# A change to a kernel

A Trainium2 kernel in Tile for eight cores. Each change is traced through the code before it is run; then its result is given, and at the end why.

## The inputs

From the reference program:

~~~python
kernel_name = 'mk_adaln_d1_jaxref_r8_ba6dca'
~~~

The reference program's inputs, by name, type and shape, before any split over the cores:

~~~text
L0_attn_x: bfloat16 [4, 512, 256]
L0_attn_W_in: bfloat16 [256, 256]
L0_attn_W_gate: bfloat16 [1024, 256]
L0_attn_b_gate: bfloat16 [1024]
L0_attn_rms_w: bfloat16 [64]
L0_attn_W_out: bfloat16 [256, 256]
L0_ffn_gate_w: bfloat16 [16, 256]
L0_ffn_w1: bfloat16 [16, 352, 256]
L0_ffn_w2: bfloat16 [16, 256, 176]
L0_ffn_shared_w1: bfloat16 [704, 256]
L0_ffn_shared_w2: bfloat16 [256, 352]
L0_c: bfloat16 [4, 256]
L0_wmod: bfloat16 [256, 1536]
~~~

## The kernel

This version passes the check below.

~~~python
import concourse.bass as bass
from concourse import mybir
from concourse.libnrt import PhysicalAddress
from concourse.replica_groups import get_dma_mask_from_physical
BF = mybir.dt.bfloat16
F32 = mybir.dt.float32
ACT = mybir.ActivationFunctionType
OP = mybir.AluOpType
ENG = mybir.EngineType
B_AXES = ("core_a", "core_b")
def input_shard_spec():
    return {
        "L0_attn_x": (B_AXES, None, None),
        "L0_c": (B_AXES, None),
    }
def kernel(tc, ins, outs):
    nc = tc.nc
    with (
        tc.tile_pool(name="sb", bufs=1) as sb,
        tc.tile_pool(name="wk", bufs=4) as wk,
        tc.tile_pool(name="dr", bufs=1, space=bass.MemoryType.DRAM) as dr,
        tc.tile_pool(name="ps", bufs=6, space=bass.MemoryType.PSUM) as ps,
        tc.tile_pool(name="acc", bufs=1, space=bass.MemoryType.PSUM) as accp,
    ):
        with tc.manual_schedule(engines={ENG.PE, ENG.Activation, ENG.DVE, ENG.Pool, ENG.SP}):
            body(tc, nc, ins, outs, sb, wk, dr, ps, accp)
def body(tc, nc, ins, outs, sb, wk, dr, ps, accp):
    V, S, G, T = nc.vector, nc.scalar, nc.gpsimd, nc.tensor
    x = ins["L0_attn_x"]
    w1 = ins["L0_ffn_w1"]
    w2 = ins["L0_ffn_w2"]
    wmod = ins["L0_wmod"]
    out = outs[0].rearrange("b s f -> (b s) f")
    def bank(name, dt=F32):
        return ps.tile([128, 512 if dt == F32 else 1024], dt, name=name, tag="b")
    zer = sb.tile([128, 512], BF, name="zer")
    V.memset(zer[:], 0.0)
    rows = sb.tile([8, 128], BF, name="rows")
    rmr = sb.tile([1, 128], BF, name="rmr")
    eps6 = sb.tile([128, 1], F32, name="eps6")
    V.memset(eps6[:], 1e-6)
    mhalf = sb.tile([128, 4], F32, name="mhalf")
    V.memset(mhalf[:], -0.5)
    hsel = sb.tile([128, 2], BF, name="hsel")
    V.memset(hsel[:], 0.0)
    V.memset(hsel[0:64, 0:1], 1.0 / 64)
    V.memset(hsel[64:128, 1:2], 1.0 / 64)
    half_v = V.partition_id() % 2
    own_v = bass.ds(half_v * 256, 256)
    own_vt = [bass.ds(half_v * 256 + t * 128, 128) for t in range(2)]
    own_t = nc.tensor.partition_id() % 2
    ident = sb.tile([128, 128], BF, name="ident")
    G.memset(ident[:], 1.0)
    G.affine_select(ident[:], ident[:], pattern=[[-1, 128]], compare_op=OP.is_equal, fill=0.0, base=0, channel_multiplier=1)
    py = [accp.tile([128, 512], F32, name=f"py{t}") for t in range(2)]
    idle = [py[1]]
    def warm(n, w=256):
        for _ in range(n):
            T.matmul(idle[0][:, 0:w], zer[:, 0:128], zer[:, 0:w], start=True, stop=True)
    xt = sb.tile([128, 4, 256], BF, name="xt")
    xf = x.rearrange("b s f -> (b s) f")
    nc.sync.dma_start(xt[:, 0:2, :], xf[0:256, :].rearrange("(t p) f -> p t f", p=128))
    S.dma_start(xt[:, 2:4, :], xf[256:512, :].rearrange("(t p) f -> p t f", p=128))
    crow = sb.tile([2, 128], BF, name="crow")
    G.dma_start(crow[:], ins["L0_c"].rearrange("b (k p) -> (b k) p", p=128))
    win = sb.tile([128, 2, 256], BF, name="win")
    wm = sb.tile([128, 2, 1536], BF, name="wm")
    wmr = wmod.rearrange("(k p) n -> p k n", p=128)
    S.dma_start(win[:], ins["L0_attn_W_in"].rearrange("(k p) n -> p k n", p=128))
    S.dma_start(wm[:, :, 0:512], wmr[:, :, 0:512])
    b4 = ins["L0_attn_b_gate"].rearrange("(hf h2 t d) -> hf t h2 d", hf=2, h2=2, t=4)
    for hf in range(2):
        G.dma_start(rows[hf * 4:hf * 4 + 4, :].rearrange("t (h d) -> t h d", h=2), b4[hf])
    G.dma_start(rmr[:].rearrange("o (h d) -> o h d", h=2),
                ins["L0_attn_rms_w"].rearrange("(o d) -> o d", o=1).unsqueeze(1).to_broadcast([1, 2, 64]))
    wgT = sb.tile([128, 2, 1024], BF, name="wgT")
    for hf in range(2):
        nc.sync.dma_start_transpose(wgT[:, :, hf * 512:(hf + 1) * 512], ins["L0_attn_W_gate"][hf * 512:(hf + 1) * 512, :])
    gwT = sb.tile([128, 2, 16], BF, name="gwT")
    won = sb.tile([128, 2, 256], BF, name="won")
    nc.sync.dma_start(wm[:, :, 512:1536], wmr[:, :, 512:1536])
    nc.sync.dma_start(won[:], ins["L0_attn_W_out"].rearrange("(k p) n -> p k n", p=128))
    nc.sync.dma_start_transpose(gwT[:], ins["L0_ffn_gate_w"][:, :])
    sw1T = sb.tile([128, 2, 704], BF, name="sw1T")
    w2f = w2.rearrange("e h i -> (e h) i")
    sw2 = ins["L0_ffn_shared_w2"]
    w2T = sb.tile([128, 16, 256], BF, name="w2T")
    w2tn = sb.tile([128, 2, 16, 48], BF, name="w2tn")
    w2t = sb.tile([128, 6, 256], BF, name="w2t")
    sw2T = sb.tile([128, 3, 256], BF, name="sw2T")
    for k in range(2):
        nc.sync.dma_start(w2tn[:, k], w2.rearrange("e (k p) i -> p k e i", p=128)[:, k, :, 128:176])
    w1f = w1.rearrange("e o h -> (e o) h")
    w1T = [sb.tile([128, 2, 4, 352], BF, name=f"w1T{j}") for j in range(4)]
    for j in range(4):
        nc.sync.dma_start_transpose(
            w1T[j][:].rearrange("p k e o -> p k (e o)"), w1f[j * 1408:(j + 1) * 1408, :])
    nc.sync.dma_start_transpose(sw1T[:], ins["L0_ffn_shared_w1"][:, :])
    nc.sync.dma_start_transpose(sw2T[:, 2, :], sw2[:, 224:352])
    for j in range(2):
        nc.sync.dma_start_transpose(
            w2T[:, 8 * j:8 * j + 8, :].rearrange("p e h -> p (e h)"), w2f[j * 2048:(j + 1) * 2048, 0:128])
    st = sb.tile([128, 4, 6], F32, name="st")
    mv = sb.tile([128, 4, 2], F32, name="mv")
    ve1 = sb.tile([128, 4], F32, name="ve1")
    rs1 = sb.tile([128, 4], F32, name="rs1")
    wup = sb.tile([128, 1], F32, name="wup")
    S.activation(wup[:], eps6[:], ACT.Tanh)
    own_s = bass.ds((S.partition_id() % 2) * 256, 256)
    xm = sb.tile([128, 4, 256], BF, name="xm")
    dg1 = [sb.tile([128, 128], BF, name=f"dg1{t}") for t in range(4)]
    def stats1(tt):
        ts = (2 * tt, 2 * tt + 1)
        sl = slice(2 * tt, 2 * tt + 2)
        for t in ts:
            V.bn_stats(st[:, t, :], xt[:, t, :])
        for t in ts:
            V.bn_aggr(mv[:, t, :], st[:, t, :])
        V.tensor_scalar(ve1[:, sl], mv[:, sl, 1], 1e-5, None, op0=OP.add)
        G.tensor_tensor(rs1[:, sl], ve1[:, sl], mhalf[:, 0:2], op=OP.pow)
    def center_s(t):
        S.activation(xm[:, t, :], xt[:, t, :], ACT.Identity, bias=mv[:, t, 0:1], scale=-1.0)
    def diag1(tt):
        for t in (2 * tt, 2 * tt + 1):
            V.tensor_scalar(dg1[t][:], ident[:], rs1[:, t:t + 1], -1.0, op0=OP.mult, op1=OP.mult)
    warm(10)
    pcr = bank("pcr", BF)
    T.transpose(pcr[:, 0:2], crow[:], ident[0:2, 0:2])
    stats1(0)
    th = sb.tile([128, 2], F32, name="th")
    scl = sb.tile([128, 2], BF, name="scl")
    center_s(0)
    center_s(1)
    S.activation(th[:], pcr[:, 0:2], ACT.Tanh, scale=0.5)
    stats1(1)
    V.scalar_tensor_tensor(scl[:], th[:], 1.0, pcr[:, 0:2], op0=OP.add, op1=OP.mult)
    diag1(0)
    V.tensor_scalar(xm[:, 3, :], xt[:, 3, :], mv[:, 3, 0:1], -1.0, op0=OP.subtract, op1=OP.mult)
    center_s(2)
    wgi = [sb.tile([128, 2, 512], BF, name=f"wgi{i}") for i in range(2)]
    def fuse(hf, m, p, ks=(0, 1)):
        for k in ks:
            T.matmul(p[:], win[:, k, m * 128:(m + 1) * 128],
                     wgT[:, k, hf * 512:(hf + 1) * 512].rearrange("p (h2 t d) -> p t h2 d", h2=2, t=4),
                     start=(k == 0), stop=(k == 1))
        return p
    md = sb.tile([128, 12], F32, name="md")
    hT = sb.tile([128, 2, 512], BF, name="hT")
    rms = sb.tile([128, 1], F32, name="rms")
    bg = sb.tile([128, 2, 4], F32, name="bg")
    bgh = sb.tile([128, 2, 4], F32, name="bgh")
    pt = [[bank("pt") for _ in range(2)] for _ in range(2)]
    def tr1(tt):
        for k in range(2):
            for t in range(2):
                q = 2 * tt + t
                T.matmul(pt[tt][k][:, t * 128:(t + 1) * 128], xm[:, q, k * 128:(k + 1) * 128], dg1[q][:], start=True, stop=True)
    def mod1_v(tt):
        V.tensor_scalar(hT[:, 0, tt * 256:tt * 256 + 256], pt[tt][0][:, 0:256], md[:, 2:3], md[:, 0:1], op0=OP.mult, op1=OP.add)
    def mod1_s(tt):
        S.activation(hT[:, 1, tt * 256:tt * 256 + 256], pt[tt][1][:, 0:256], ACT.Identity, bias=md[:, 1:2], scale=md[:, 3:4])
    f00 = fuse(0, 0, py[0])
    S.copy(wgi[0][:, 0, :], f00[:])
    pm = bank("pm")
    for j in range(4):
        for k in range(2):
            T.matmul(pm[:, j:j + 1], wm[:, k, j * 128:(j + 1) * 128], scl[:, k:k + 1], start=(k == 0), stop=(k == 1))
    V.tensor_scalar(md[:, 0:2], pm[:, 0:2], 0.5, None, op0=OP.mult)
    V.tensor_scalar(md[:, 2:4], pm[:, 2:4], 0.5, 1.0, op0=OP.mult, op1=OP.add)
    tr1(0)
    f01 = fuse(0, 1, bank("pwg"))
    diag1(1)
    mod1_s(0)
    S.copy(wgi[0][:, 1, 0:256], f01[:, 0:256])
    mod1_v(0)
    tr1(1)
    T.transpose(pm[:, 0:4].bitcast(BF), rows[:], ident[0:8, 0:8])
    f1 = [fuse(1, 0, py[1])]
    mod1_s(1)
    mod1_v(1)
    V.tensor_scalar(bgh[:].rearrange("p hf t -> p (hf t)"), pm[:, 0:4].bitcast(BF), 0.5, None, op0=OP.mult)
    V.tensor_copy(bg[:].rearrange("p hf t -> p (hf t)"), pm[:, 0:4].bitcast(BF))
    V.tensor_copy(wgi[0][:, 1, 256:512], f01[:, 256:512])
    def gate(hf, t, sl, n):
        pg = bank("pg")
        for k in range(2):
            T.matmul(pg[:, 0:n], wgi[hf][:, k, t * 128:(t + 1) * 128], hT[:, k, sl], start=(k == 0), stop=(k == 1))
        return pg
    ft = [sb.tile([128, 512], F32, name=f"ft{h}") for h in range(2)]
    it = [sb.tile([128, 512], BF, name=f"it{h}") for h in range(2)]
    ct = [sb.tile([128, 512], BF, name=f"ct{h}") for h in range(2)]
    ic = [sb.tile([128, 512], BF, name=f"ic{h}") for h in range(2)]
    cc = [sb.tile([128, 512], F32, name=f"cc{h}") for h in range(2)]
    ot = [sb.tile([128, 256], BF, name=f"ot{h}") for h in range(2)]
    full, lo, hi = slice(0, 512), slice(0, 256), slice(256, 512)
    def f_gate(hf, sl):
        n = sl.stop - sl.start
        pf = gate(hf, 1, sl, n)
        S.activation(ft[hf][:, sl], pf[:, 0:n], ACT.Tanh, bias=bgh[:, hf, 1:2], scale=0.5)
    def i_gate(hf):
        G.tensor_scalar(ft[hf][:], ft[hf][:], 0.5, 0.5, op0=OP.mult, op1=OP.add)
        pi = gate(hf, 0, full, 512)
        S.activation(it[hf][:], pi[:], ACT.Exp, bias=bg[:, hf, 0:1])
    def c_gate(hf, sl):
        n = sl.stop - sl.start
        pc = gate(hf, 3, sl, n)
        S.activation(ct[hf][:, sl], pc[:, 0:n], ACT.Tanh, bias=bg[:, hf, 3:4])
    def scan_in(hf, sl):
        V.tensor_tensor(ic[hf][:, sl], it[hf][:, sl], ct[hf][:, sl], op=OP.mult)
    def scan(hf, sl):
        V.tensor_tensor_scan(cc[hf][:, sl], ft[hf][:, sl], ic[hf][:, sl],
                             cc[hf][:, 255:256] if sl.start else 0.0, op0=OP.mult, op1=OP.add)
    f_gate(0, lo)
    f1.append(fuse(1, 1, bank("pwg"), (0,)))
    f_gate(0, hi)
    i_gate(0)
    fuse(1, 1, f1[1], (1,))
    c_gate(0, full)
    for m in range(2):
        V.tensor_copy(wgi[1][:, m, :], f1[m][:])
    scan_in(0, full)
    scan(0, full)
    f_gate(1, full)
    i_gate(1)
    c_gate(1, full)
    scan_in(1, full)
    scan(1, full)
    pm2 = bank("pm2")
    for i, j in enumerate((4, 5, 10, 11, 6, 7, 8, 9)):
        for k in range(2):
            T.matmul(pm2[:, i:i + 1], wm[:, k, j * 128:(j + 1) * 128], scl[:, k:k + 1], start=(k == 0), stop=(k == 1))
    prm = bank("prm", BF)
    T.transpose(prm[:, 0:1], rmr[:], ident[0:1, 0:1])
    S.activation(md[:, 4:10], pm2[:, 0:6], ACT.Copy, scale=0.5)
    S.activation(md[:, 10:12], pm2[:, 6:8], ACT.Copy, scale=0.5, bias=1.0)
    gg = sb.tile([128, 6], F32, name="gg")
    sg = sb.tile([128, 4], F32, name="sg")
    G.tensor_scalar(sg[:], md[:, 4:8], 0.0, 0.5, op0=OP.is_ge, op1=OP.subtract)
    G.tensor_tensor(gg[:, 0:4], md[:, 4:8], sg[:], op=OP.mult)
    G.tensor_scalar(gg[:, 0:4], gg[:, 0:4], 0.125, 4.0, op0=OP.max, op1=OP.mult)
    G.tensor_tensor(gg[:, 0:4], gg[:, 0:4], sg[:], op=OP.mult)
    wos = sb.tile([128, 2, 256], BF, name="wos")
    woT = sb.tile([128, 2, 256], BF, name="woT")
    sq = [sb.tile([128, 256], BF, name=f"sq{h}") for h in range(2)]
    vv = [sb.tile([128, 4], F32, name=f"vv{h}") for h in range(2)]
    rsc = [sb.tile([128, 4], BF, name=f"rsc{h}") for h in range(2)]
    hh = sb.tile([128, 2, 256], BF, name="hh")
    pos = []
    def ogate(hf, po):
        S.activation(ot[hf][:], po[:, 0:256], ACT.Tanh, bias=bgh[:, hf, 2:3], scale=0.5)
    def meansq(hf):
        p = bank("pms")
        for t in range(2):
            T.matmul(p[:, t * 2:t * 2 + 2], sq[hf][:, t * 128:(t + 1) * 128], hsel[:], start=True, stop=True)
        return p
    def spread(hf, t, p):
        for h2 in range(2):
            T.matmul(p[h2 * 64:h2 * 64 + 64, 0:128],
                     rsc[hf][:, t * 2 + h2:t * 2 + h2 + 1].to_broadcast([128, 64]), ident[:], start=True, stop=True)
    cn = [[sb.tile([128, 128], F32, name=f"cn{h}{t}") for t in range(2)] for h in range(2)]
    tn = [[sb.tile([128, 128], BF, name=f"tn{h}{t}") for t in range(2)] for h in range(2)]
    def normed(hf, t, p):
        V.tensor_tensor(cn[hf][t][:], cc[hf][:, own_vt[t]], p[:, 0:128], op=OP.mult)
        S.activation(tn[hf][t][:], cn[hf][t][:], ACT.Tanh, scale=rms[:])
    def gated(hf, t):
        tl = slice(t * 128, (t + 1) * 128)
        V.tensor_tensor(hh[:, hf, tl], ot[hf][:, tl], tn[hf][t][:], op=OP.mult)
    S.activation(sq[0][:], cc[0][:, own_s], ACT.Square)
    po = [gate(hf, 2, bass.ds(own_t * 256, 256), 256) for hf in range(2)]
    ogate(0, po[0])
    ms0 = meansq(0)
    S.activation(vv[0][:], ms0[:, 0:4], ACT.Identity, bias=eps6[:])
    G.tensor_tensor(rsc[0][:], vv[0][:], mhalf[:], op=OP.pow)
    ogate(1, po[1])
    w2tv = w2tn[:].rearrange("p k e (q c) -> p k (e q) c", q=8)
    for c0, nch in ((0, 4), (4, 2)):
        p = bank("pw2", BF)
        for c in range(c0, c0 + nch):
            for k in range(2):
                o_ = (c - c0) * 256 + k * 128
                T.transpose(p[:, o_:o_ + 128], w2tv[:, k, :, c], ident[:])
        S.copy(w2t[:, c0:c0 + nch, :].rearrange("p c h -> p (c h)"), p[:, 0:256 * nch])
    V.tensor_tensor(sq[1][:], cc[1][:, own_v], cc[1][:, own_v], op=OP.mult)
    V.tensor_copy(rms[:], prm[:, 0:1])
    ms1 = meansq(1)
    pr = [bank("pr") for t in range(2)]
    for t in range(2):
        spread(0, t, pr[t])
    def w_out(d):
        V.tensor_scalar(wos[:, d, :], won[:, d, :], gg[:, d:d + 1], 0.5, op0=OP.mult, op1=OP.mult)
    w_out(0)
    V.tensor_scalar(vv[1][:], ms1[:, 0:4], 1e-6, None, op0=OP.add)
    for t in range(2):
        G.tensor_tensor(rsc[1][:, 2 * t:2 * t + 2], vv[1][:, 2 * t:2 * t + 2], mhalf[:, 0:2], op=OP.pow)
    w_out(1)
    V.reciprocal(gg[:, 4:6], gg[:, 2:4])
    pw = bank("pw", BF)
    for c in range(2):
        for d in range(2):
            T.transpose(pw[:, c * 256 + d * 128:c * 256 + (d + 1) * 128], wos[:, d, c * 128:(c + 1) * 128], ident[:])
    S.copy(woT[:, 0, :], pw[:, 0:256])
    for hf in range(2):
        V.tensor_scalar(ot[hf][:], ot[hf][:], 1.0, None, op0=OP.add)
    for t in range(2):
        normed(0, t, pr[t])
    px = py
    for t in range(2):
        T.matmul(px[t][:, 0:256], ident[:], xt[:, bass.ds(own_t * 2 + t, 1), :].squeeze(1), start=True, stop=False)
    for t in range(2):
        spread(1, t, pr[t])
    pt2 = [[bank("pt2") for _ in range(2)] for _ in range(2)]
    pl = bank("pl")
    idle[0] = pl
    normed(1, 0, pr[0])
    S.copy(woT[:, 1, :], pw[:, 256:512])
    gated(0, 0)
    gated(0, 1)
    warm(1, 128)
    for t in range(2):
        T.matmul(px[t][:, 0:256], hh[:, 0, t * 128:(t + 1) * 128], woT[:, 0, :], start=False, stop=False)
    warm(1, 128)
    normed(1, 1, pr[1])
    gated(1, 0)
    gated(1, 1)
    grd = dr.tile([2, 2, 128], F32, name="grd")
    gbr = sb.tile([128, 2, 256], F32, name="gbr")
    G.dma_start(grd[:].rearrange("a k p -> p (a k)"), gg[:, 2:6])
    S.activation(wup[:], eps6[:], ACT.Silu)
    w1t = sb.tile([128, 2, 2, 16, 48], BF, name="w1t")
    def w1_tail(j):
        for k in range(2):
            G.tensor_copy(w1t[:, k, :, 4 * j:4 * j + 4, :],
                          w1T[j][:, k].rearrange("p e (u o) -> p u e o", u=2)[:, :, :, 128:176])
    w1_tail(0)
    w1_tail(1)
    x2 = sb.tile([128, 2, 256], F32, name="x2")
    h2T = sb.tile([128, 2, 256], BF, name="h2T")
    st2 = sb.tile([128, 2, 6], F32, name="st2")
    mv2 = sb.tile([128, 2, 2], F32, name="mv2")
    ve2 = sb.tile([128, 2], F32, name="ve2")
    rs2 = sb.tile([128, 2], F32, name="rs2")
    xn2 = sb.tile([128, 2, 256], BF, name="xn2")
    dg = [sb.tile([128, 128], BF, name=f"dg{t}") for t in range(2)]
    for t in range(2):
        if t:
            warm(1)
        T.matmul(px[t][:, 0:256], hh[:, 1, t * 128:(t + 1) * 128], woT[:, 1, :], start=False, stop=True)
    def ve2_(t):
        V.tensor_scalar(ve2[:, t:t + 1], mv2[:, t, 1:2], 1e-5, None, op0=OP.add)
        G.tensor_tensor(rs2[:, t:t + 1], ve2[:, t:t + 1], mhalf[:, t:t + 1], op=OP.pow)
    def aggr2(t):
        V.bn_aggr(mv2[:, t, :], st2[:, t, :])
        S.activation(xn2[:, t, :], px[t][:, 0:256], ACT.Identity, bias=mv2[:, t, 0:1], scale=-1.0)
    V.bn_stats(st2[:, 0, :], px[0][:, 0:256])
    aggr2(0)
    V.bn_stats(st2[:, 1, :], px[1][:, 0:256])
    ve2_(0)
    aggr2(1)
    ve2_(1)
    G.dma_start(gbr[:].rearrange("p a h -> p (a h)"),
                grd[:].rearrange("a k p -> (a k p)").unsqueeze(0).to_broadcast([128, 512]))
    warm(9)
    for t in range(2):
        tl = slice(t * 128, (t + 1) * 128)
        V.tensor_scalar(dg[t][:], ident[:], rs2[:, t:t + 1], -1.0, op0=OP.mult, op1=OP.mult)
        if t:
            warm(1)
        for k in range(2):
            T.matmul(pt2[t][k][:, 0:128], xn2[:, t, k * 128:(k + 1) * 128], dg[t][:], start=True, stop=True)
    for t in range(2):
        tl = slice(t * 128, (t + 1) * 128)
        V.tensor_scalar(h2T[:, 0, tl], pt2[t][0][:, 0:128], md[:, 10:11], md[:, 8:9], op0=OP.mult, op1=OP.add)
        S.activation(h2T[:, 1, tl], pt2[t][1][:, 0:128], ACT.Identity, bias=md[:, 9:10], scale=md[:, 11:12])
    for t in range(2):
        S.copy(x2[:, t, :], px[t][:, 0:256])
    w1_tail(2)
    w1_tail(3)
    xh = sb.tile([128, 256], BF, name="xh")
    w1tv = w1t[:].rearrange("p k u e (q c) -> p k u (e q) c", q=8)
    G.memset(sw2T[0:32, 2, :], 0.0)
    units = ([("e", e) for e in range(6)] + [("t", c) for c in range(6)] + [("s", 0), ("s", 128)]
             + [("e", e) for e in range(6, 16)] + [("s", 224)])
    groups = [units[u:u + 2] for u in range(0, 25, 2)]
    u_of = {un: i for i, un in enumerate(units)}
    mm = sb.tile([128, 25, 256], BF, name="mm")
    CB = sb.tile([128, 16, 256], BF, name="CB")
    CBt = sb.tile([128, 256], BF, name="CBt")
    def lhs(kind, c, k, up):
        if kind == "s":
            return sw1T[:, k, up * 352 + c:up * 352 + c + 128]
        if kind == "e":
            return w1T[c // 4][:, k, c % 4, up * 176:up * 176 + 128]
        return w1tv[:, k, up, :, c]
    acts = {}
    def open_group(g):
        acts[g] = (bank("pg1"), bank("pu1"))
    def products(g, up, ts=slice(0, 256)):
        p = acts[g][up]
        for i, (kind, c) in enumerate(groups[g]):
            for k in range(2):
                T.matmul(p[:, i * 256 + ts.start:i * 256 + ts.stop], lhs(kind, c, k, up), h2T[:, k, ts], start=(k == 0), stop=(k == 1))
    def gate_half(g):
        n = 256 * len(groups[g])
        pg, pu = acts[g]
        sl_ = wk.tile([128, 512], BF, name="sl")
        S.activation(sl_[:, 0:n], pg[:, 0:n], ACT.Silu)
        if g in (2, 4, 6, 8, 10):
            us = wk.tile([128, 512], BF, name="us")
            S.copy(us[:, 0:n], pu[:, 0:n])
            pu = us
        acts[g] = (sl_, pu)
    def first(g, between=None):
        open_group(g)
        products(g, 0)
        if between:
            between()
        products(g, 1)
        gate_half(g)
    def glu(g):
        grp = groups[g]
        u0, n = u_of[grp[0]], 256 * len(grp)
        sl_, pu = acts.pop(g)
        V.tensor_tensor(mm[:, u0:u0 + len(grp), :].rearrange("p c t -> p (c t)"), pu[:, 0:n], sl_[:, 0:n], op=OP.mult)
    def weigh(g, eng=V):
        grp = groups[g]
        u0 = u_of[grp[0]]
        kind, c0 = grp[0]
        if kind == "e":
            eng.tensor_tensor(mm[:, u0:u0 + 2, :], mm[:, u0:u0 + 2, :], CB[:, c0:c0 + 2, :], op=OP.mult)
        elif kind == "t":
            V.tensor_tensor(mm[:, u0:u0 + 2, :], mm[:, u0:u0 + 2, :], CBt[:].unsqueeze(1).to_broadcast([128, 2, 256]), op=OP.mult)
    def rhs2(u):
        kind, c = units[u]
        if kind == "s":
            return sw2T[:, {0: 0, 128: 1, 224: 2}[c], :]
        return w2T[:, c, :] if kind == "e" else w2t[:, c, :]
    parts = [(t, slice(a, b)) for t, cols in ((0, (0, 128, 256)), (1, (0, 64, 128, 192, 256))) for a, b in zip(cols, cols[1:])]
    pys = {}
    def second(i, us):
        t, cs = parts[i]
        for u in us:
            T.matmul(pys[i][:, cs], mm[:, u, t * 128:(t + 1) * 128], rhs2(u)[:, cs], start=(u == 6), stop=(u == 24))
    def of(*gs):
        return [u_of[un] for g in gs for un in groups[g]]
    lasts = ([("e", e) for e in range(10, 14)], [("e", 14), ("e", 15), ("s", 224)])
    us_last = [[u_of[un] for un in grp] for grp in lasts]
    def last_first(t, j):
        tl = slice(t * 128, (t + 1) * 128)
        pg, pu = bank("pg1"), bank("pu1")
        for up, p in enumerate((pg, pu)):
            for i, (kind, c) in enumerate(lasts[j]):
                for k in range(2):
                    T.matmul(p[:, i * 128:(i + 1) * 128], lhs(kind, c, k, up), h2T[:, k, tl], start=(k == 0), stop=(k == 1))
        n = 128 * len(lasts[j])
        sl_ = wk.tile([128, 512], BF, name="sl")
        S.activation(sl_[:, 0:n], pg[:, 0:n], ACT.Silu)
        if j == 0:
            us = wk.tile([128, 512], BF, name="us")
            S.copy(us[:, 0:n], pu[:, 0:n])
            pu = us
        acts[t, j] = (sl_, pu)
    def last_glu(t, j):
        tl = slice(t * 128, (t + 1) * 128)
        u0, m = us_last[j][0], len(lasts[j])
        sl_, pu = acts.pop((t, j))
        V.tensor_tensor(mm[:, u0:u0 + m, tl], pu[:, 0:m * 128].rearrange("p (c t) -> p c t", c=m),
                        sl_[:, 0:m * 128].rearrange("p (c t) -> p c t", c=m), op=OP.mult)
    def last_weigh(t, j):
        tl = slice(t * 128, (t + 1) * 128)
        u0, e0, m = us_last[j][0], lasts[j][0][1], 4 - 2 * j
        V.tensor_tensor(mm[:, u0:u0 + m, tl], mm[:, u0:u0 + m, tl], CB[:, e0:e0 + m, tl], op=OP.mult)
    ls = sb.tile([128, 2, 16], F32, name="ls")
    m8 = sb.tile([128, 2, 8], F32, name="m8")
    nm = sb.tile([128, 2], F32, name="nm")
    tz = sb.tile([128, 2, 16], F32, name="tz")
    den = sb.tile([128, 2, 16], F32, name="den")
    ex = sb.tile([128, 2, 16], F32, name="ex")
    sm = sb.tile([128, 2], F32, name="sm")
    cmb = sb.tile([128, 2, 16], BF, name="cmb")
    cmx = sb.tile([128, 2, 16, 8], BF, name="cmx")
    cbT = sb.tile([16, 256], BF, name="cbT")
    cbd = dr.tile([16, 256], BF, name="cbd")
    pct = []
    def logits():
        for t in range(2):
            for k in range(2):
                T.matmul(pl[:, t * 16:(t + 1) * 16], h2T[:, k, t * 128:(t + 1) * 128], gwT[:, k, :], start=(k == 0), stop=(k == 1))
        V.tensor_copy(ls[:].rearrange("p t e -> p (t e)"), pl[:, 0:32])
        for t in range(2):
            V.max(m8[:, t, :], ls[:, t, :])
        V.tensor_scalar(nm[:], m8[:, :, 0], -0.5, None, op0=OP.mult)
        for t in range(2):
            S.activation(tz[:, t, :], ls[:, t, :], ACT.Tanh, bias=nm[:, t:t + 1], scale=0.5)
    def combine_rows():
        pct.append(bank("pct"))
        for t in range(2):
            T.matmul(pct[0][0:16, t * 128:(t + 1) * 128], cmb[:, t, :], ident[:], start=True, stop=True)
    t0, t1 = slice(0, 128), slice(128, 256)
    open_group(0)
    open_group(1)
    products(0, 0, t0)
    products(0, 1, t0)
    products(1, 0, t0)
    logits()
    products(0, 0, t1)
    products(0, 1, t1)
    gate_half(0)
    V.tensor_scalar(den[:], tz[:], -1.0, 1.0, op0=OP.mult, op1=OP.add)
    V.reciprocal(den[:], den[:])
    glu(0)
    products(1, 0, t1)
    products(1, 1)
    gate_half(1)
    for t in range(2):
        V.scalar_tensor_tensor(ex[:, t, :], tz[:, t, :], 1.0, den[:, t, :], op0=OP.add, op1=OP.mult, accum_out=sm[:, t:t + 1])
    V.reciprocal(sm[:], sm[:])
    glu(1)
    first(2)
    for t in range(2):
        V.tensor_scalar(ex[:, t, :], ex[:, t, :], sm[:, t:t + 1], None, op0=OP.mult)
    for t in range(2):
        V.scalar_tensor_tensor(cmb[:, t, :], ls[:, t, :], m8[:, t, 5:6], ex[:, t, :], op0=OP.is_ge, op1=OP.mult)
    glu(2)
    first(3)
    glu(3)
    first(4)
    combine_rows()
    V.tensor_copy(cbT[:], pct[0][0:16, 0:256])
    nc.sync.dma_start(cbd[:], cbT[:])
    for j in range(4):
        nc.sync.dma_start(CB[:, 4 * j:4 * j + 4, :], cbd[4 * j:4 * j + 4, :].unsqueeze(0).to_broadcast([128, 4, 256]))
    nc.sync.dma_start_transpose(sw2T[:, 0:2, :], sw2[:, 0:256])
    for t in range(2):
        V.tensor_copy(cmx[:, t], cmb[:, t, :].unsqueeze(2).to_broadcast([128, 16, 8]))
    glu(4)
    first(5)
    pcb = pct[0][:, 256:512]
    for t in range(2):
        T.matmul(pcb[:, t * 128:(t + 1) * 128], cmx[:, t].rearrange("p e q -> p (e q)"), ident[:], start=True, stop=True)
    S.copy(CBt[:], pcb[:, 0:256])
    glu(5)
    first(6)
    glu(6)
    weigh(3)
    weigh(4)
    V.tensor_tensor(xh[:], x2[:, 1, :], gbr[:, 1, :], op=OP.mult)
    first(7)
    glu(7)
    weigh(5)
    first(8)
    glu(8)
    weigh(0, G)
    weigh(1)
    weigh(2)
    last_first(0, 0)
    weigh(7)
    last_glu(0, 0)
    weigh(8)
    last_first(0, 1)
    last_glu(0, 1)
    last_weigh(0, 0)
    last_weigh(0, 1)
    last_first(1, 0)
    pys[0], pys[1] = py[0], bank("py0")
    early = of(3, 4, 5, 0, 1, 2, 7, 8, 6)
    second(0, early)
    second(0, us_last[0] + us_last[1])
    second(1, early)
    last_glu(1, 0)
    last_weigh(1, 0)
    second(1, us_last[0] + us_last[1])
    last_first(1, 1)
    mine = [sb.tile([128, 256], BF, name=f"mine{t}") for t in range(2)]
    every = [sb.tile([128, 8, 256], BF, name=f"every{t}") for t in range(2)]
    outv = out.rearrange("(r a p) f -> a p r f", r=8, p=128)
    cores = [PhysicalAddress.from_phys(p) for p in range(128)]
    by_logical = {pa.to_logical(): pa for pa in cores}
    peers = 16 * 3 + 8 * 4
    with tc.collective(replica_groups=[list(range(8))], shared_outs=[e[:] for e in every], sems=2 * len(parts)) as cl:
        for i in range(2):
            t, cs = parts[i]
            yg = wk.tile([128, 256], F32, name="yg")
            V.tensor_tensor(yg[:, cs], pys[i][:, cs], gbr[:, 0, cs], op=OP.mult)
            V.tensor_tensor(mine[0][:, cs], yg[:, cs], x2[:, 0, cs], op=OP.add)
        last_glu(1, 1)
        last_weigh(1, 1)
        def start1(i):
            t, cs = parts[i]
            pys[i] = py[1] if i == 2 else bank(f"py{i}")
            second(i, of(3))
            T.matmul(pys[i][:, cs], ident[:], xh[:, cs], start=False, stop=False)
            second(i, early[2:])
        def end1(i):
            t, cs = parts[i]
            second(i, us_last[0] + us_last[1])
            V.tensor_tensor(mine[1][:, cs], pys[i][:, cs], gbr[:, 0, cs], op=OP.mult)
        start1(2)
        start1(3)
        end1(2)
        end1(3)
        for i in range(4, len(parts)):
            start1(i)
            end1(i)
        for arm in tc.SwitchCoreId([ENG.Pool], n=128):
            rank = arm.logical % 8
            first_rank = by_logical[arm.logical - rank]
            if rank:
                mask = get_dma_mask_from_physical(arm.pa.phys, first_rank.phys)
                for i, (t, cs) in enumerate(parts):
                    cl.remote_dma(every[t][:, rank, cs], mine[t][:, cs], remote_sem=cl.sems[i], pid=first_rank.pnc,
                                  routing_id=first_rank.rid, dma_engine_mask=mask, local_sem=cl.sems[i + len(parts)])
                for i, (t, cs) in enumerate(parts):
                    cl.wait_inc(cl.sems[i + len(parts)], mask.bit_count(), acquire_for_writing=[mine[t][:, cs]],
                                block_collective=True)
            else:
                cl.wait_entry_barrier(synchronizes=[e[:] for e in every])
                for i, (t, cs) in enumerate(parts):
                    cl.wait_inc(cl.sems[i], peers, acquire=[every[t][:, 1:8, cs]])
    pid = nc.sync.partition_id()
    with tc.If(pid == 0):
        nc.sync.dma_start(outv[0][:, 0, :], mine[0][:])
        nc.sync.dma_start(outv[0][:, 1:8, :], every[0][:, 1:8, :])
        tail = [cs for t, cs in parts if t]
        for cs in tail:
            if cs is tail[-1]:
                nc.sync.dma_start(outv[1][:, 0, :], mine[1][:])
            nc.sync.dma_start(outv[1][:, 1:8, cs], every[1][:, 1:8, cs])
~~~

## The check

Each version is built for the chip and then run in the instruction-level simulator with its race detector on. The run must end, and the outputs must be finite and agree with the reference within bounds. A version can fail by a data race, a semaphore race, a deadlock, NaN or inf, wrong values, a read of memory that it has not written, or a refusal by the build. The simulator fills memory that was never written with NaN and refuses most reads of bytes that still belong to an earlier tile. Tile gives a tile its slot at its first write; tiles of one tag take their slots in the order in which the code first writes them, while other ready work may be reordered; a deadlock over slots is found when the kernel is built. The race detector takes semaphore waits and drains, with what follows from them, as order. Queue order serves between TensorE's matmuls and transposes, except in the row-tile case below; on another engine it does not order a compute instruction's write after an earlier compute instruction's read, whatever the distance. It also counts as data races, when nothing orders them, two engines on one PSUM bank and 32-partition quadrant, reads included; two matmuls from different row tiles of one tiling mode into one bank and quadrant; and two Pool instructions in which different Q7 cores both read or both write the same 16 partitions, the cores being counted from each operand's start partition. A wait on an engine's compute instruction covers its earlier compute instructions. Most reads of SBUF or PSUM bytes last written under another tensor's name are refused, padding included.

## Change 1, to the kernel above

~~~diff
--- before.py
+++ after.py
@@ -346,8 +346,7 @@
             warm(1)
         T.matmul(px[t][:, 0:256], hh[:, 1, t * 128:(t + 1) * 128], woT[:, 1, :], start=False, stop=True)
     def ve2_(t):
-        V.tensor_scalar(ve2[:, t:t + 1], mv2[:, t, 1:2], 1e-5, None, op0=OP.add)
-        G.tensor_tensor(rs2[:, t:t + 1], ve2[:, t:t + 1], mhalf[:, t:t + 1], op=OP.pow)
+        G.tensor_scalar(rs2[:, t:t + 1], mv2[:, t, 1:2], 1e-5, -0.5, op0=OP.add, op1=OP.pow)
     def aggr2(t):
         V.bn_aggr(mv2[:, t, :], st2[:, t, :])
         S.activation(xn2[:, t, :], px[t][:, 0:256], ACT.Identity, bias=mv2[:, t, 0:1], scale=-1.0)
~~~

### Trace

1. The diff has one hunk, in `ve2_(t)`. The Vector add `V.tensor_scalar(ve2[:, t:t + 1], mv2[:, t, 1:2], 1e-5, ...)` and the Pool power `G.tensor_tensor(rs2..., ve2..., mhalf..., op=OP.pow)` become one Pool instruction: `G.tensor_scalar(rs2[:, t:t + 1], mv2[:, t, 1:2], 1e-5, -0.5, op0=OP.add, op1=OP.pow)`. It touches `mv2`, `rs2`, `ve2` (now unwritten) and one read of `mhalf`. No PSUM bank, pool tag or explicit semaphore changes.

2. Operand shapes and memory. `mv2` is `[128, 2, 2]` F32 in `sb`, so `mv2[:, t, 1:2]` is `[128, 1]`; `rs2[:, t:t + 1]` is `[128, 1]` F32. Both start at partition 0 in SBUF. For t=0 the read is element 1 and the write element 0; for t=1 the read is element 3 and the write element 1. Pool cannot reach PSUM, and neither operand is in PSUM. Byte offsets are 4 and 12, multiples of the 4-byte element size.

3. Is a two-op `tensor_scalar` with immediates legal on Pool? The passing code issues `G.tensor_scalar(ft[hf][:], ft[hf][:], 0.5, 0.5, op0=OP.mult, op1=OP.add)` and `G.tensor_scalar(sg[:], md[:, 4:8], 0.0, 0.5, op0=OP.is_ge, op1=OP.subtract)`, so the form exists there. `OP.pow` also runs on Pool, in `G.tensor_tensor(rs1...)`, with a tensor exponent. What stays open is pow as op1 of `tensor_scalar` on Pool with an immediate exponent. The Trainium skill does not say which ALU operations Pool's `tensor_scalar` takes. The printed lines show both ingredients separately, so a refusal is a residual possibility without a supporting line.

4. Arithmetic order. The input is the first operand: op0 gives var + 1e-5, then op1 gives (var + 1e-5) ** -0.5. Operand order for pow is base first in the old `tensor_tensor` with in0=`ve2`, in1=`mhalf`. In `tensor_scalar` the stream value is the left operand, as `V.tensor_scalar(xm[:, 3, :], xt[:, 3, :], mv[:, 3, 0:1], -1.0, op0=OP.subtract, op1=OP.mult)` shows: (x - mean) * -1 is needed to match `center_s`, which forms -x + mean. That confirms stream minus scalar. Hence the base is var + eps and the exponent -0.5; the value equals the old one to rounding.

5. Could the base be zero or negative? Variance from `bn_aggr` over 256 columns is non-negative apart from rounding, plus 1e-5, just as before. No new NaN arises.

6. Who orders `mv2` for Pool? `aggr2(0)` writes `mv2[:, 0, :]` on Vector through `V.bn_aggr`. The Pool instruction reads `mv2[:, 0, 1:2]` afterwards in program order, and Tile records the read-after-write through the access history and emits the semaphore wait. The removed Vector add carried a Vector-to-Vector dependency on `bn_aggr`, and Pool's wait on that add covered it; the new direct Vector-to-Pool edge replaces both. Under `tc.manual_schedule` the semaphores still come from the tracked dependencies, since none of these lines carries an explicit wait.

7. Second trip. Code order is `bn_stats(1)`, `ve2_(0)`, `aggr2(1)`, `ve2_(1)`. While Pool reads element 1 of `mv2` for t=0, `aggr2(1)` writes elements 2 and 3 on Vector. Bytes 4-7 against 8-15 are disjoint, so there is no shared memory access to race on. `mv2` has no later writer, which closes the write-after-read side.

8. Readers of the result: `V.tensor_scalar(dg[t][:], ident[:], rs2[:, t:t + 1], -1.0, ...)` reads `rs2` on Vector after Pool writes it, the same edge as before. Scalar's `aggr2` reads `mv2[:, t, 0:1]` alongside Pool's read of element 1; two SBUF reads do not conflict.

9. Neighbours on Pool: before are the `w1_tail(1)` copies, which write `w1t`; after is the `G.dma_start(gbr...)` of `grd`. None names `rs2` or `mv2`. Consecutive Pool `[128, 1]` instructions start at partition 0, so each core keeps its own 16 partitions.

10. `ve2` is still created by `sb.tile([128, 2], F32, name="ve2")` but never written or read. A tile gets its slot at its first write, so this one takes none; no remaining line reads it. `mhalf` still serves `rs1` and `rsc`, so it is not left dangling. Does an unused tile stop the build? The printed lines give no rule making it an error.

11. Weighing: the ordering, values and shapes all close. The riskiest new access is Pool's direct read of `mv2[:, t, 1:2]`, closed by the tracked edge from `V.bn_aggr(mv2[:, t, :], st2[:, t, :])`. The remaining doubt is the build's treatment of pow as op1 on Pool and of the unused tile. The forecast is that the version passes.

Verdict before the run: it passes the check (chance of passing: 85 in 100).

### Result

The version was refused by the build.

~~~text
AssertionError: tensor_scalar on nc.gpsimd: op0=add and op1=pow must each be one of bypass, add, subtract, mult, max, min, is_equal, is_gt, is_ge, is_le, is_lt, the Pool engine's TENSOR_SCALAR op set (neuron-cc: NCC_IXCG966 "Instruction engine check failed (Pool)"; a bit-vector op pair is a Vector-engine-only form there, NCC_IBIR766). not_equal and the bit-vector ops run on nc.vector.tensor_scalar; divide, pow, mod and abs_max on neither engine's tensor_scalar
~~~

## Trying a fix

The build refuses a `tensor_scalar` on `nc.gpsimd` with op0=add and op1=pow: pow is outside the printed Pool set, and the message says that neither engine's `tensor_scalar` takes it. The only such line is the one the change wrote in `ve2_(t)`, traced first by `ve2_(0)`. The passing code raises to a power only through `G.tensor_tensor` with `mhalf` as exponent; its Pool `tensor_scalar` lines use mult, add, is_ge, subtract and max. A repair that keeps the change's aim can form variance + 1e-5 without the Vector instruction that the change removed, and take the power through `tensor_tensor`. Splitting the line on Pool does both. Moving the pow form to Vector would be refused too. No other printed `tensor_scalar` uses pow.

~~~diff
--- before.py
+++ after.py
@@ -347,5 +347,6 @@
         T.matmul(px[t][:, 0:256], hh[:, 1, t * 128:(t + 1) * 128], woT[:, 1, :], start=False, stop=True)
     def ve2_(t):
-        G.tensor_scalar(rs2[:, t:t + 1], mv2[:, t, 1:2], 1e-5, -0.5, op0=OP.add, op1=OP.pow)
+        G.tensor_scalar(ve2[:, t:t + 1], mv2[:, t, 1:2], 1e-5, 1.0, op0=OP.add, op1=OP.mult)
+        G.tensor_tensor(rs2[:, t:t + 1], ve2[:, t:t + 1], mhalf[:, t:t + 1], op=OP.pow)
     def aggr2(t):
         V.bn_aggr(mv2[:, t, :], st2[:, t, :])
~~~

Add and mult are both in the printed set, multiplying by 1.0 leaves the sum unchanged, and the power is the original instruction. Pool now reads `mv2` straight from `V.bn_aggr`, an edge Tile tracks. The new Pool write and read of `ve2` both start at partition 0, so each core reads its own partitions, and Tile orders the pair as it does the `gg` chain. No slot or bank is added. A second hidden fault looks unlikely. Chance of passing: 95 in 100.

The patched version passed the check.

The run confirms that Pool's add-and-mult form builds and that the split `ve2_(t)` passes every part of the check; the patched version was not run on a chip. The patch cures the fault for the check, because the refused instruction is gone. It keeps the Vector add removed and gives up the single Pool instruction: each `t` now takes two. No other printed line needs mending.

## Why change 1 failed

An operation has to belong to the set of the instruction form that carries it, on the engine that carries it. The rule comes from the build's message; the code shows only uses consistent with it. Before the change these lines were safe because the sum was a Vector `tensor_scalar` and the power a Pool `tensor_tensor` with an exponent tensor, a form that `rs1` and `rsc` use too.

On a chip. The build refuses this version, so no program exists and nothing reaches a chip.

The trace in hindsight. Step 3 went wrong. It asked the right question and stated the open point, then let two separate facts stand in for the combination: Pool takes a two-op `tensor_scalar`, and Pool takes `OP.pow` in `tensor_tensor`. An operation legal in one instruction form was treated as probably legal in another, and step 11 kept it only as a doubt, wrongly ranked Pool's read of `mv2` as the riskier point, and forecast a pass.

The kernel before the change gave a hint. Each power in it is a `G.tensor_tensor` against `mhalf`, a tensor filled with -0.5 solely for that purpose, and a separate add precedes it: into `ve1` for `rs1`, `vv` for `rsc`, `ve2` for `rs2`. That pattern suggests a restriction without proving it.

The failing version never ran. The patched version keeps Pool's direct read of `mv2` and passed, which supports the edge from `V.bn_aggr` in step 6. The power with an immediate exponent in step 4 and the unwritten `ve2` in step 10 were not tested, since the patch removes both.

To carry over. When a change puts an operation into another instruction form or on another engine, as a fusion into one Pool `tensor_scalar` does, check each operation against the set of that form on that engine; `pow` being accepted in Pool's `tensor_tensor` does not carry over.
